# A change to a kernel

A Trainium2 kernel in raw Bass. Each change is traced through the code before it is run; then its result is given, and at the end why.

## The inputs

The reference program's inputs, by name, type and shape:

~~~text
L0_attn_x: float32 [1, 2048, 256]
L0_attn_Wqkv: float32 [256, 768]
L0_attn_Wlr: float32 [256, 12]
L0_attn_Wm: float32 [256, 4]
L0_attn_bm: float32 [4]
L0_attn_Ws: float32 [256, 4]
L0_attn_bs: float32 [4]
L0_attn_Wo: float32 [256, 256]
L0_attn_w0: float32 [4, 64, 64]
L0_attn_w1: float32 [4, 64, 64]
L0_attn_w2: float32 [4, 64, 64]
L0_attn_o_norm_g: float32 [64]
L0_attn_qk_scale: float32 [256, 2]
L0_attn_qk_offset: float32 [256, 2]
L0_ffn_gate_w: float32 [32, 256]
L0_ffn_gate_bias: float32 [32]
L0_ffn_fc1_w: float32 [128, 256]
L0_ffn_fc2_w: float32 [256, 128]
L0_ffn_w1: float32 [32, 128, 128]
L0_ffn_w2: float32 [32, 128, 128]
L0_ffn_shared_up_w: float32 [512, 256]
L0_ffn_shared_down_w: float32 [256, 512]
~~~

## The kernel

This version passes the check below. Parts that the changes do not touch are left out, as marked.

~~~python
import math
from contextlib import ExitStack
import concourse.bass as bass
from concourse import mybir
ALU = mybir.AluOpType
ACT = mybir.ActivationFunctionType
F32 = mybir.dt.float32
I32 = mybir.dt.int32
U32 = mybir.dt.uint32
AX_X = mybir.AxisListType.X
P = 128
D = 256
KT = D // P
HD = 64
NH = 4
G = 2
# ... lines 17 to 36 left out
NS = [(4.0848, -6.8946, 2.927), (3.9505, -6.3029, 2.6377), (3.7418, -5.5913, 2.3037),
      (2.8769, -3.1427, 1.2046), (2.8366, -3.0525, 1.2012)]
NI = len(NS)
LR, MOM, SCL, GATE, SMALL = 0, 12, 16, 20, 52
class Expect:
    def __init__(self, eng, sem, name, first=1, step=1):
        self.eng, self.sem, self.step, self.due = eng, sem, step, first
    def wait(self, skip=0):
        self.eng.wait_ge(self.sem, self.due)
        self.due += self.step + skip
def tiles_of(n):
    return [0] if n == 0 else [t for t in (2 * n - 1, 2 * n) if t < 16]
def build(nc, x, wall_d, rows_d, wo, fast_d, affine_d, fc1T, fc2T, e1T, e2T, upT, downT, ident_d, fixed_d, out):
# ... lines 50 to 59 left out
    with ExitStack() as ctx:
        def sb(name, shape, dtype=F32):
            return ctx.enter_context(nc.sbuf_tensor(name, shape, dtype))
        def bank(name):
            return ctx.enter_context(nc.psum_tensor(name, [P, 512], F32))
        def sem(name):
            return ctx.enter_context(nc.semaphore(name))
# ... lines 67 to 82 left out
        ident = sb("ident", [P, P])
# ... lines 84 to 89 left out
        a_tile = sb("a_tile", [P, NI, 3 * HD])
# ... lines 91 to 95 left out
        Mom = [sb(f"Mom{g}", [P, 3, HD]) for g in range(G)]
        nrm = [sb(f"nrm{g}", [P, 3]) for g in range(G)]
        X = [sb(f"X{g}", [P, 3, HD]) for g in range(G)]
        aX = [sb(f"aX{g}", [P, 3, HD]) for g in range(G)]
        XT = [sb(f"XT{g}", [P, 2, P]) for g in range(G)]
        Am = [sb(f"Am{g}", [P, 3, HD]) for g in range(G)]
        Mp = [sb(f"Mp{g}", [P, 3, HD]) for g in range(G)]
        sq3 = [sb(f"sq3{g}", [P, 3, HD]) for g in range(G)]
        r3 = [sb(f"r3{g}", [P, 6, 3]) for g in range(G)]
# ... lines 105 to 163 left out
        before = sb("before", [P, P])
# ... lines 165 to 182 left out
        CC = [ctx.enter_context(nc.psum_tensor(f"CC{g}", [P, 1024], F32)) for g in range(G)]
        CA = [CC[g][:, 0:512] for g in range(G)]
        CB = [CC[g][:, 512:1024] for g in range(G)]
        M0 = bank("M0")
        M1 = bank("M1")
        HB = bank("HB")
# ... lines 189 to 204 left out
        e_dw, e_G, e_s3, e_ssb, e_sst, e_pw, e_x = (per_group(n) for n in ("dw", "G", "s3", "ssb", "sst", "pw", "X"))
        e_ax, e_t, e_xt, e_am = (per_group(n) for n in ("aX", "turn", "XT", "Am"))
        e_prod, e_mp = (per_group(n) for n in ("product", "Mp"))
        e_up, e_rn, e_wn, e_bd, e_wt, e_WT = (per_group(n) for n in ("upd", "rn", "Wn", "W1BD", "wt", "WT"))
        e_qs, e_gsig, e_gt1, e_gh, e_qo, e_to = (sem(n) for n in ("q_side", "gate_sig", "gt1", "gh", "q_out", "to_copied"))
# ... lines 210 to 224 left out
        e_upm, e_ur, e_us = (sem(n) for n in ("shared_up", "shared_relu", "shared_sq"))
# ... lines 226 to 248 left out
        def _(sp):
            xv = x.rearrange("(t p) d -> p t d", p=P)
            sp.dma_start(x_all[:, 0, :], x[0:P, :]).then_inc(e_x0, 16)
            sp.dma_start(ident[:, :], ident_d[:, :]).then_inc(e_ident, 16)
            for dst, src in ((wall[:, :, :], wall_d[:, :, :]),
                             (rows[:, :], rows_d.partition_broadcast(P))):
                sp.dma_start(dst, src).then_inc(e_const, 16)
            sp.dma_start(x_all[:, 1:5, :], xv[:, 1:5, :]).then_inc(e_x1, 16)
            for dst, src in ((fixed[:, :, :], fixed_d[:, :, :]), (affine[:, :, :], affine_d[:, :, :]),
                             (wo_s[:, :, :], wo.rearrange("(k p) n -> p k n", p=P))):
                sp.dma_start(dst, src).then_inc(e_later, 16)
# ... lines 260 to 308 left out
        def _(pool):
            pool.iota(jrow[:, :], [[1, NJ]], base=0, channel_multiplier=0).then_inc(e_jrow, 1)
            pool.wait_ge(e_init, 1)
            def power(dst, src, expo, n):
                return pool.tensor_tensor(dst, src, expo[:, 0:n], ALU.pow)
# ... lines 314 to 334 left out
                    bass.IndirectOffsetOnAxis(ap=dest_i[:, t, j:j + 1], axis=0)).then_inc(e_gat[t // 8], 16)
            def prep_n8(m):
                pool.wait_ge(e_ss8, m + 1)
                power(r8[:, 1, :], r8[:, 0, :], half, 8).then_inc(e_n8, 1)
            def prep_kl(m):
                pool.wait_ge(e_lr, m + 1)
                for g in range(G):
                    pool.wait_ge(e_dw[g], m)
                kk = qkn[:, D:2 * D].rearrange("p (h c) -> p h c", c=HD)
                vv = sl[:, 2 * D:3 * D].rearrange("p (h c) -> p h c", c=HD)
                for dst, src, n in ((kl0, kk, 0), (kl2, kk, 2), (vl1, vv, 1)):
                    ins = pool.tensor_tensor(dst[:, :, :], src, lr[:, :, n:n + 1].to_broadcast([P, NH, HD]), ALU.mult)
                ins.then_inc(e_kl, 1)
            def window(m):
                pool.wait_ge(e_as, m)
                pool.wait_ge(e_av, m)
                pool.wait_ge(e_rawv, m + 1)
                pool.tensor_copy(akT[:, :, 0, :], akT[:, :, 1, :])
                pool.tensor_copy(vw[:, 0, :], vw[:, 1, :]).then_inc(e_win, 1)
                pool.wait_ge(e_win, 2 * m + 1)
                pool.tensor_copy(vw[:, 1, :], raw[:, 2 * D:3 * D]).then_inc(e_win, 1)
            def restore_mask():
                pool.wait_ge(e_sm, 1)
                pool.wait_ge(e_later, 16 * NLATER)
                pool.tensor_copy(mask[:, 0, :], mask_prev[:, :]).then_inc(e_mask, 1)
            def k_u(i, g):
# ... lines 361 to 367 stand in the diff
                pool.tensor_tensor(aX[g][:, :, :].rearrange("p w c -> p (w c)"),
                                   X[g][:, :, :].rearrange("p w c -> p (w c)"), a_tile[:, it, :],
                                   ALU.mult).then_inc(e_ax[g], 1)
            def row_pow(m, g):
                pool.wait_ge(e_rn[g], m + 1)
                power(r3[g][:, 4, :], r3[g][:, 3, :], half, 3).then_inc(e_pw[g], 1)
            def rms_pow(i):
                pool.wait_ge(e_msq, 2 * i + 2)
                power(r4[:, 1, :], r4[:, 0, :], neghalf, 4).then_inc(e_rms, 1)
            def shared_sq(i):
                pool.wait_ge(e_ur, i + 1)
                pool.tensor_tensor(us[:, :, :], ur[:, :, :], ur[:, :, :], ALU.mult).then_inc(e_us, 1)
            def body(i, last):
                if last:
                    shared_sq(i)
                    rms_pow(i)
                    while moved:
                        moved.pop(0)()
                    return
                m = i + 1
                first = i == 0
                k_u(i, 0)
# ... lines 390 to 396 stand in the diff
                    for n, st in ((5, 1), (6, 4), (7, 6), (8, 8)):
                        fill[st] = fill.get(st, []) + [lambda n=n: prep_rstd(n)]
                for st in range(4 * NI):
                    if st % 4 == 0:
                        for g in range(G):
                            ax(i, g, st // 4)
                    for f in fill.get(st, []):
                        f()
                    if (SCAT_STEP, 6) <= (i, st) and moved:
                        if i > 5:
                            if (i, st) >= GATHER_AT:
                                moved.pop(0)()
                        elif len(moved) > 2 * NT:
                            moved.pop(0)()
                for g in range(G):
                    row_pow(m, g)
            GATHER_AT = (14, 3)
            moved = [lambda n=n: scatter(n) for n in range(2 * NT)] + [lambda n=n: gather(n) for n in range(2 * NT)]
            prep_rstd(0)
            for g in range(G):
                row_pow(0, g)
            prep_n8(0)
            for n in range(1, 5):
                prep_rstd(n)
            window(0)
            prep_kl(0)
# ... lines 423 to 427 left out
        def _(act):
            for g in range(G):
                act.dma_start(Wn[g][:, :, :], fast_d[g]).then_inc(e_ttw, 16)
            for dst, src in ((gf_s[:, :, 0:P], fc1T.rearrange("(k p) n -> p k n", p=P)),
                             (gf_s[:, :, P:P + E], wall_d[:, :, 3 * D + GATE:3 * D + SMALL]),
                             (up_s[:, :, :], upT.rearrange("(k p) n -> p k n", p=P))):
                act.dma_start(dst, src).then_inc(e_ffn_w, 16)
            for dst, src in ((down_s[:, :, :], downT.rearrange("(k p) n -> p k n", p=P)), (fc2_s[:, :], fc2T)):
                act.dma_start(dst, src).then_inc(e_ffn_w, 16)
# ... lines 437 to 445 left out
            def ln_xnT(n):
                act.wait_ge(e_pt, n + 1)
                t = tiles_of(n)
                src = (M0 if n == 0 else HB)[:, 0:len(t) * D]
                a(xnT_all[:, t[0]:t[-1] + 1, :, :].rearrange("p n k c -> p (n k c)"), src, ACT.Copy).then_inc(e_xnT, 1)
# ... lines 451 to 489 left out
            def k_side(i, g):
                act.wait_ge(e_k[g], i + 1)
                a(ks[g][:, 0, :], CB[g][:, 0:P], ACT.Sigmoid)
                a(ks[g][:, 1:3, :].rearrange("p w c -> p (w c)"), CB[g][:, P:3 * P], ACT.Copy).then_inc(e_kc[g], 1)
            def xt(i, g, it):
                act.wait_ge(e_t[g], NI * i + it + 1)
                a(XT[g][:, :, :].rearrange("p w c -> p (w c)"), CA[g][:, 0:2 * P], ACT.Copy).then_inc(e_xt[g], 1)
            def w_T(m, g):
                act.wait_ge(e_wt[g], m + 1)
                for h in range(2):
                    c = slice(h * HD, (h + 1) * HD)
                    ins = a(WT[g][c, :, c], CA[g][0:HD, 0:3 * P].rearrange("p (w c) -> p w c", w=3)[:, :, c], ACT.Copy)
# ... lines 502 to 506 left out
            def q_out(i):
                act.wait_ge(e_qo, i + 1)
                a(to[:, :], M1[:, 0:D], ACT.Copy)
                a(tsq[:, :], M1[:, 0:D], ACT.Square).then_inc(e_to, 1)
            def shared_relu(i):
                act.wait_ge(e_upm, i + 1)
                a(ur[:, :, :].rearrange("p s t -> p (s t)"), M0[:, :], ACT.Relu).then_inc(e_ur, 1)
# ... lines 514 to 548 left out
            def y_slot(i, k):
                y_side(i, k)
                extra(i, k, 0)
            def h_slot(i, k):
                h_relu(i, k)
                extra(i, k, 1)
# ... lines 555 to 562 left out
                a(prT[:, :, :, :].rearrange("p h w k -> p (h w k)"), M1[:, :], ACT.Copy).then_inc(e_prT, 1)
            def comb_T(i):
                act.wait_ge(e_ct, i + 1)
                a(combT[:, :, :].rearrange("p h k -> p (h k)"), M1[:, 0:D], ACT.Copy).then_inc(e_combT, 1)
            def last_yT(n):
                act.wait_ge(e_yt, n + 1)
                a(yT[:, :, :].rearrange("p n c -> p (n c)"), HB[:, 0:2 * P], ACT.Copy).then_inc(e_yT, 1)
            def body(i, last):
                if last:
                    gate_sig(i)
                    shared_relu(i)
                    q_out(i)
                    act.preload_act_table_set("natural_log_exp_and_others")
                    probs(i)
                    probs_T(i)
                    comb_T(i)
                    for n in range(NT // 2):
                        last_yT(n)
                    return
                m = i + 1
                k_side(i, 0)
                k_side(i, 1)
                gate_sig(i)
                y_slot(i, 0)
                h_slot(i, 0)
                def to_exp():
# ... lines 589 to 597 stand in the diff
                        11: [lambda: lr_exp(m)], 12: [lambda: prep_qkT(m)],
                        13: [lambda: probs(i), lambda: h_slot(i, 4)], 14: [lambda: lr_ln(m)],
                        15: [lambda: probs_T(i), to_sigmoid, lambda: y_slot(i, 5)],
                        18: [lambda: comb_T(i)]}
                if i == SORT_STEP:
                    fill[0].append(gate_scores)
                for st in range(4 * NI):
                    if st % 4 == 0:
                        for g in range(G):
                            xt(i, g, st // 4)
                    for f in fill.get(st, []):
                        f()
                h_slot(i, 5)
                y_slot(i, 6)
                h_slot(i, 6)
                for g in range(G):
                    w_T(m, g)
            act.preload_act_table_set("sigmoid_and_others")
            act.wait_ge(e_init, 2)
            ln_xnT(0)
            prep_qk(0)
            prep_v(0)
            prep_small(0)
            prep_sq8(0)
            for g in range(G):
                w_T(0, g)
            prep_vT(0)
            act.preload_act_table_set("natural_log_exp_and_others")
            lr_exp(0)
            prep_qkT(0)
            lr_ln(0)
            act.preload_act_table_set("sigmoid_and_others")
            ln_apply(1)
            body(0, False)
            for i in range(1, LAST):
                body(i, False)
# ... lines 634 to 640 stand in the diff
            d_in = [Expect(pe, e_dgr[g], f"d_in{g}") for g in range(G)]
            wn_in = [Expect(pe, e_wn[g], f"wn_in{g}", first=2) for g in range(G)]
            kl_in = Expect(pe, e_kl, "kl_in")
            pe.wait_ge(e_ident, 16)
            pe.wait_ge(e_init, 2)
            def mm(out_, lhsT, rhs, start=True, stop=True):
                return pe.matmul(out_, lhsT, rhs, start=start, stop=stop)
            def ln_turned(n):
                pe.wait_ge(e_xn, n + 1)
                if n:
                    pe.wait_ge(e_xnT, n)
                for l, t in enumerate(tiles_of(n)):
                    for k in range(KT):
                        ins = pe.transpose((M0 if n == 0 else HB)[:, (l * KT + k) * P:(l * KT + k + 1) * P],
                                           xn[t % 4][:, k * P:(k + 1) * P], ident[:, :])
                ins.then_inc(e_pt, 1)
            def gate_rows(n):
                pe.wait_ge(e_ffn_w, 16 * NFFN)
                pe.wait_ge(e_xnT, n + 2)
                pe.wait_ge(e_gl, n)
                for l in range(2):
                    for k in range(KT):
                        ins = mm(YB[:, l * (P + E):(l + 1) * (P + E)], xnT_all[:, 2 * n + l, k, :], gf_s[:, k, :],
                                 k == 0, k == KT - 1)
                ins.then_inc(e_pre, 1)
            def prefixes():
# ... lines 667 to 687 left out
            def prep_turn_v(m):
                pe.wait_ge(e_slv, m + 1)
                pe.wait_ge(e_rawqk, m + 1)
                for g in range(G):
                    ins = pe.transpose(M0[:, g * P:(g + 1) * P], sl[:, 2 * D + g * P:2 * D + (g + 1) * P], ident[:, :])
                ins.then_inc(e_pnv, 1)
            def prep_turn_qk(m):
                pe.wait_ge(e_qkn, m + 1)
                pe.wait_ge(e_mmc, m + 1)
                for n in range(4):
                    ins = pe.transpose(M1[:, n * P:(n + 1) * P], qkn[:, n * P:(n + 1) * P], ident[:, :])
                ins.then_inc(e_pnqk, 1)
            def k_side(i, g):
                pe.wait_ge(e_qkT, i + 1)
                pe.wait_ge(e_vT, i + 1)
                pe.wait_ge(e_WT[g], i + 1)
                mm(CB[g][:, 0:2 * P], qkT[:, 2 + g, :], WT[g][:, W0:W2 + 1, :].rearrange("p w c -> p (w c)"))
                pe.wait_ge(e_bd[g], i + 1)
                mm(CB[g][:, 2 * P:3 * P], vT[:, g, :], W1BD[g][:, :]).then_inc(e_k[g], 1)
            def grads(i, g):
                if g == 0:
                    kl_in.wait()
                d_in[g].wait()
                for h in range(2):
                    c = slice(h * HD, (h + 1) * HD)
                    mm(CA[g][c, 0:HD], dga[g][:, c], kl0[:, 2 * g + h, :])
                    mm(CA[g][c, HD:2 * HD], dhb[g][:, c], kl2[:, 2 * g + h, :])
                    ins = mm(CA[g][c, 2 * HD:3 * HD], vl1[:, 2 * g + h, :], hid[g][:, c])
                ins.then_inc(e_dw[g], 1)
# ... lines 717 to 732 stand in the diff
                gram(CB[g], high, 1, low)
                gram(CA[g][:, 2 * P:], low, 1, low)
                gram(CA[g][:, 2 * P:], low, 1, high).then_inc(e_prod[g], 1)
            def ns_pair(g, bank_, ready, left, right):
                ready[g].wait()
                for w in range(3):
                    for h in range(2):
                        c = slice(h * HD, (h + 1) * HD)
                        ins = mm(bank_[g][c, w * HD:(w + 1) * HD], left[g][c, w, :], right[g][c, w, :])
                ins.then_inc(e_prod[g], 1)
            def turn_w(m, g):
                if isinstance(m, int):
                    if m == 0:
                        pe.wait_ge(e_ttw, 16 * G)
                    else:
                        pe.wait_ge(e_wn[g], m)
                else:
                    wn_in[g].wait()
                for w in range(3):
                    ins = pe.transpose(CA[g][0:HD, w * P:(w + 1) * P], Wn[g][:, w, :], ident[:, :])
                ins.then_inc(e_wt[g], 1)
            def q_side(i):
                pe.wait_ge(e_ot, i)
                for g in range(G):
                    pe.wait_ge(e_WT[g], i + 1)
# ... lines 758 to 762 left out
            def q_out(i):
                pe.wait_ge(e_gh, i + 1)
                pe.wait_ge(e_aT, i + 1)
                for g in range(G):
                    ins = mm(M1[:, g * P:(g + 1) * P], gh[:, g, :], WT[g][:, W1, :])
                ins.then_inc(e_qo, 1)
            def att_turn(i):
                pe.wait_ge(e_combT, i)
                pe.wait_ge(e_rawqk, i + 1)
                for n in range(4):
                    ins = pe.transpose(M1[:, n * P:(n + 1) * P], raw[:, n * P:(n + 1) * P], ident[:, :])
# ... lines 774 to 784 left out
            def att_turn_p(i, last):
# ... lines 786 to 790 left out
                for h in range(NAH):
                    for w in range(2):
                        n = 2 * h + w
                        ins = pe.transpose(M1[:, n * P:(n + 1) * P], pr[:, h, w, :], ident[:, :])
# ... lines 795 to 801 left out
            def turn_comb(i):
                pe.wait_ge(e_comb, i + 1)
                pe.wait_ge(e_prT, i + 1)
                for k in range(KT):
                    ins = pe.transpose(M1[:, k * P:(k + 1) * P], comb[:, k * P:(k + 1) * P], ident[:, :])
                ins.then_inc(e_ct, 1)
            def shared_up(i, part):
                if part == 0:
                    pe.wait_ge(e_gh, i + 1)
                for c in range(part * SC // 2, (part + 1) * SC // 2):
                    for k in range(KT):
                        ins = mm(M0[:, c * P:(c + 1) * P], up_s[:, k, c * P:(c + 1) * P], xnT_all[:, i, k, :],
                                 k == 0, k == KT - 1)
                if part == 1:
                    ins.then_inc(e_upm, 1)
            def turn_rows(j):
# ... lines 818 to 822 left out
                pe.transpose(YB[:, P:2 * P], xs[b][:, 0:P], ident[:, :]).then_inc(e_xst, 1)
            def h_slot(i, k):
                n = h_unit(i, k)
                if n is not None:
                    j, b = n // HALVES, n // HALVES % RING
                    if n == 0:
                        pe.wait_ge(e_xnT, NL)
                    else:
                        pe.wait_ge(e_hs, 2 * n - 1)
                    if n % HALVES == 0:
                        pe.wait_ge(e_xsT, j + 1)
                        pe.wait_ge(e_tile[b], 32 * (j // RING + 1))
                    for e in range(EU):
                        ins = mm(HB[:, e * P:(e + 1) * P], e1_s[b][:, n % HALVES * EU + e, :], xsT[j % 2][:, :])
                    ins.then_inc(e_h, 1)
                extra(i, k, 1)
            def y_slot(i, k):
                n = y_unit(i, k)
                if n is not None:
                    j, b = n // HALVES, n // HALVES % RING
                    pe.wait_ge(e_hw, n + 1)
                    if n % HALVES == 0:
                        pe.wait_ge(e_yo, j)
                        pe.wait_ge(e_xsT, min(j + 2, NJ))
                    for e in range(EU):
                        first, final = n % HALVES == 0 and e == 0, n % HALVES == HALVES - 1 and e == EU - 1
                        ins = mm(YB[:, 0:P], hb[n % RING][:, e, :], e2_s[b][:, n % HALVES * EU + e, :], first, final)
                    ins.then_inc(e_y, 1)
                j = turn_tile(i, k)
                if j is not None:
                    turn_rows(j)
                extra(i, k, 0)
# ... lines 855 to 861 left out
            def last_turn(n):
                pe.wait_ge(e_ys, n + 1)
                pe.wait_ge(e_yT, n)
                for l in range(2):
                    ins = pe.transpose(HB[:, l * P:(l + 1) * P], ys[:, l, :], ident[:, :])
# ... lines 867 to 882 left out
                    ins = mm(M0[:, 0:D], combT[:, k, :], wo_s[:, k, :], False, k == KT - 1)
                ins.then_inc(e_out, 1)
            def body(i, last):
                if last:
                    q_side(i)
                    att_turn(i)
                    shared_up(i, 0)
                    shared_up(i, 1)
                    q_out(i)
                    att_scores(i, True)
                    att_turn_p(i, True)
                    att_pv(i)
                    turn_comb(i)
                    out_down(i, 0)
                    out_down(i, 1)
                    out_wo(i)
                    for n in range(NT // 2):
                        last_turn(n)
                        last_fc2(n)
                    return
                m = i + 1
                k_side(i, 0)
                k_side(i, 1)
                q_side(i)
                att_turn(i)
                y_slot(i, 0)
# ... lines 909 to 920 stand in the diff
                        11: [lambda: att_scores(i, False)], 12: [lambda: prep_turn_qk(m)],
                        13: [lambda: h_slot(i, 4)],
                        15: [lambda: att_turn_p(i, False), lambda: y_slot(i, 5)], 16: [lambda: att_pv(i)],
                        18: [lambda: turn_comb(i)],
                        19: [lambda: out_down(i, 0), lambda: out_down(i, 1)]}
                if i == SORT_STEP:
                    fill[7] = [prefixes] + fill[7]
# ... lines 928 to 940 stand in the diff
                            ns_pair(g, CB, mp_in, Mp, X)
                    for f in fill.get(st, []):
                        f()
                h_slot(i, 5)
                y_slot(i, 6)
                out_wo(i)
                h_slot(i, 6)
                turn_w(m, 0)
                turn_w(m, 1)
            ln_turned(0)
            for g in range(G):
                turn_w(0, g)
            pe.wait_ge(e_const, 16 * NCONST)
            prep_qk(0)
            prep_qk_more(0)
            prep_v(0)
            prep_mom(0)
            prep_turn_v(0)
            prep_turn_qk(0)
            pe.wait_ge(e_ffn_w, 16 * NFFN)
            pe.wait_ge(e_later, 16 * NLATER)
            body(0, False)
            for i in range(1, LAST):
                body(i, False)
            body(LAST, True)
        @block.vector
        def _(dve):
# ... lines 968 to 970 left out
            for it in range(NI):
                nc.vector.memset(a_tile[:, it, :], NS[it][0])
# ... lines 973 to 976 left out
            for g in range(G):
                nc.vector.memset(Mom[g][:, :, :], 0.0)
# ... lines 979 to 981 left out
            rt = Expect(dve, e_rt, "route_step")
# ... lines 983 to 1024 left out
            def prep_qkn(m):
# ... lines 1026 to 1032 left out
                nc.vector.tensor_tensor(heads(qkn[:, :], 8), heads(sl[:, 0:2 * D], 8),
                                        r8[:, 3, :].unsqueeze(2).to_broadcast([P, 8, HD]), ALU.mult).then_inc(e_qkn, 1)
# ... lines 1035 to 1061 left out
            def k_side(i):
                tt, stt = nc.vector.tensor_tensor, nc.vector.scalar_tensor_tensor
                sg, hbm, dhi = ([ks[g][:, n, :] for g in range(G)] for n in range(3))
                def silu(g):
                    dve.wait_ge(e_kc[g], i + 1)
                    tt(kt[g][:, 0, :], CB[g][:, 0:P], sg[g], ALU.mult).then_inc(e_kd[g], 1)
# ... lines 1068 to 1074 left out
                    dve.wait_ge(e_kd[g], 3 * i + 3)
                    dve.wait_ge(e_ku[g], i + 1)
                    tt(dga[g][:, :], kt[g][:, 2, :], kt[g][:, 3, :], ALU.mult).then_inc(e_dgr[g], 1)
                def hidden(g):
                    tt(hid[g][:, :], kt[g][:, 0, :], hbm[g], ALU.mult)
                def dhidden(g):
                    tt(dhb[g][:, :], kt[g][:, 0, :], dhi[g], ALU.mult)
                for step, g in ((silu, 0), (slope, 0), (hidden, 0), (silu, 1), (derivative, 0), (dhidden, 0), (slope, 1),
                                (through, 0), (hidden, 1), (derivative, 1), (dhidden, 1), (through, 1)):
                    step(g)
            def grad(i):
                flat = "p w c -> p (w c)"
                for g in range(G):
                    dve.wait_ge(e_dw[g], i + 1)
                    nc.vector.scalar_tensor_tensor(Mom[g][:, :, :].rearrange(flat), Mom[g][:, :, :].rearrange(flat),
                                                   mmc[:, g:g + 1], CA[g][:, 0:3 * HD], ALU.mult, ALU.add).then_inc(e_G[g], 1)
                for g in range(G):
                    dve.wait_ge(e_G[g], i + 1)
                    nc.vector.tensor_tensor(sq3[g][:, :, :], Mom[g][:, :, :], Mom[g][:, :, :], ALU.mult).then_inc(e_s3[g], 1)
                for g in range(G):
                    dve.wait_ge(e_s3[g], 2 * i + 1)
                    nc.vector.tensor_reduce(r3[g][:, 0, :], sq3[g][:, :, :], AX_X, ALU.add).then_inc(e_s3[g], 1)
            def sum_copy(i, g):
                dve.wait_ge(e_ssb[g], i + 1)
                nc.vector.tensor_copy(r3[g][:, 1, :], CB[g][:, 0:3]).then_inc(e_sst[g], 1)
            def x_first(i):
# ... lines 1101 to 1115 stand in the diff
                nc.vector.scalar_tensor_tensor(Mp[g][:, :, :].rearrange("p w c -> p (w c)"),
                                               Am[g][:, :, :].rearrange("p w c -> p (w c)"), b / c, CA[g][:, 0:3 * HD],
                                               ALU.mult, ALU.add).then_inc(e_mp[g], 1)
            def ns_x(i, g, it):
                dve.wait_ge(e_prod[g], 3 * NI * i + 3 * it + 3)
                dve.wait_ge(e_ax[g], NI * i + it + 1)
                nc.vector.scalar_tensor_tensor(X[g][:, :, :].rearrange("p w c -> p (w c)"), CB[g][:, 0:3 * HD], NS[it][2],
                                               aX[g][:, :, :].rearrange("p w c -> p (w c)"), ALU.mult, ALU.add)\
                    .then_inc(e_x[g], 1)
            def row_sums(m, g):
                nc.vector.tensor_tensor(sq3[g][:, :, :], Wn[g][:, :, :], Wn[g][:, :, :], ALU.mult).then_inc(e_up[g], 1)
                dve.wait_ge(e_up[g], 5 * m + 1)
                nc.vector.tensor_reduce(r3[g][:, 3, :], sq3[g][:, :, :], AX_X, ALU.add).then_inc(e_rn[g], 1)
            def update(i, g):
                dve.wait_ge(e_x[g], (NI + 1) * i + NI + 1)
                nc.vector.tensor_tensor(Wn[g][:, :, :], Wn[g][:, :, :], X[g][:, :, :], ALU.add).then_inc(e_up[g], 1)
                dve.wait_ge(e_up[g], 5 * i + 5)
                row_sums(i + 1, g)
            def renorm(m):
                for g in range(G):
                    dve.wait_ge(e_pw[g], 2 * m + 1)
                    nc.vector.tensor_scalar(r3[g][:, 4, :], r3[g][:, 4, :], 1e-5, None, ALU.add).then_inc(e_up[g], 1)
                    dve.wait_ge(e_up[g], 5 * m + 2)
                    nc.vector.reciprocal(r3[g][:, 5, :], r3[g][:, 4, :]).then_inc(e_up[g], 1)
                    dve.wait_ge(e_up[g], 5 * m + 3)
                    nc.vector.tensor_tensor(r3[g][:, 5, :], r3[g][:, 5, :], nrm[g][:, :], ALU.mult).then_inc(e_up[g], 1)
                    dve.wait_ge(e_up[g], 5 * m + 4)
                    nc.vector.tensor_tensor(Wn[g][:, :, :], Wn[g][:, :, :],
                                            r3[g][:, 5, :].unsqueeze(2).to_broadcast([P, 3, HD]), ALU.mult).then_inc(e_wn[g], 1)
# ... lines 1145 to 1158 left out
            def q_ms(i):
                dve.wait_ge(e_to, i + 1)
                nc.vector.tensor_reduce(r4[:, 0, :], heads(tsq[:, :], NH), AX_X, ALU.add).then_inc(e_msq, 1)
                dve.wait_ge(e_msq, 2 * i + 1)
                nc.vector.tensor_scalar(r4[:, 0, :], r4[:, 0, :], 1.0 / HD, 1e-5, ALU.mult, ALU.add).then_inc(e_msq, 1)
            def q_norm(i):
                nc.vector.tensor_tensor(r4[:, 2, :], z[:, SCL:GATE], sgs[:, SCL - MOM:GATE - MOM], ALU.mult).then_inc(e_tf, 1)
                dve.wait_ge(e_tf, 3 * i + 1)
                dve.wait_ge(e_rms, i + 1)
                nc.vector.tensor_tensor(r4[:, 3, :], r4[:, 2, :], r4[:, 1, :], ALU.mult).then_inc(e_tf, 1)
                dve.wait_ge(e_tf, 3 * i + 2)
                nc.vector.tensor_tensor(heads(tt1[:, :], NH), heads(to[:, :], NH),
                                        r4[:, 3, :].unsqueeze(2).to_broadcast([P, NH, HD]), ALU.mult).then_inc(e_tf, 1)
                dve.wait_ge(e_tf, 3 * i + 3)
                nc.vector.tensor_tensor(heads(ttt[:, :], NH), heads(tt1[:, :], NH),
                                        og_s[:, :].unsqueeze(1).to_broadcast([P, NH, HD]), ALU.mult).then_inc(e_ttt, 1)
            def att_scale(i):
                dve.wait_ge(e_at, i + 1)
                dve.wait_ge(e_win, 2 * i + 1)
                for c, dst in ((0, [aqT[:, h, :] for h in range(NAH)]), (1, [akT[:, h, 1, :] for h in range(NAH)])):
                    for h in range(NAH):
                        n = 2 * c + h
                        ins = nc.vector.tensor_scalar(dst[h], M1[:, n * P:(n + 1) * P], affine[:, h, c:c + 1],
                                                      affine[:, h, 2 + c:3 + c], ALU.mult, ALU.add)
                ins.then_inc(e_aT, 1)
            def att_mask(i):
# ... lines 1185 to 1187 left out
                nc.vector.tensor_tensor(sm[:, :, :, :].rearrange("p h w k -> p h (w k)"), heads(M0[:, :], NAH),
                                        mask[:, :, :].rearrange("p w k -> p (w k)").unsqueeze(1)
                                        .to_broadcast([P, NAH, 2 * P]), ALU.add).then_inc(e_sm, 1)
# ... lines 1191 to 1196 left out
            def att_out(i):
# ... lines 1198 to 1201 left out
                nc.vector.tensor_tensor(heads(att[:, :], NAH), heads(M0[:, 0:D], NAH),
                                        r2[:, 3, :].unsqueeze(2).to_broadcast([P, NAH, P]), ALU.mult).then_inc(e_at2, 1)
# ... lines 1204 to 1206 left out
            def route():
                tt, ts, stt = nc.vector.tensor_tensor, nc.vector.tensor_scalar, nc.vector.scalar_tensor_tensor
                def biased():
                    dve.wait_ge(e_scores, 1)
                    return tt(sbias[:, :, :], sc[:, :, :], gb[:, :].unsqueeze(1).to_broadcast([P, NT, E]), ALU.add)
# ... lines 1212 to 1220 left out
                def beaten():
                    for n in range(NG):
                        if n + 1 < NG:
                            ins = tt(beat[:, :, n, n + 1:NG], gs[:, :, n:n + 1].to_broadcast([P, NT, NG - 1 - n]),
                                     gs[:, :, n + 1:NG], ALU.is_ge)
                        if n:
                            ins = tt(beat[:, :, n, 0:n], gs[:, :, n:n + 1].to_broadcast([P, NT, n]), gs[:, :, 0:n], ALU.is_gt)
# ... lines 1228 to 1234 left out
                def masked():
                    return stt(msk[:, :, :].rearrange("p t (g c) -> p (t g) c", g=NG),
                               pen[:, :, :].rearrange("p t g -> p (t g)").unsqueeze(2).to_broadcast([P, NT * NG, EPG]), -NEG,
# ... lines 1238 to 1256 left out
                def weights():
                    return stt(cw[:, :, :], csel[:, :, :], ROUTED_SCALE, csum[:, 1, :].unsqueeze(2).to_broadcast([P, NT, E]),
# ... lines 1259 to 1265 left out
                def doubling(n):
                    def run():
                        by = 1 << n
                        src, dst = pre[n % 2], pre[1 - n % 2]
                        nc.vector.tensor_copy(dst[:, 1:1 + by, :], src[:, 1:1 + by, :])
                        return tt(dst[:, 1 + by:NT + 1, :], src[:, 1 + by:NT + 1, :], src[:, 1:NT + 1 - by, :], ALU.add)
                    return run
                def enough():
                    dve.wait_ge(e_jrow, 2)
                    return tt(many[:, :, :], pre[0][:, NT, :].unsqueeze(2).to_broadcast([P, NG, NT]),
                              jrow_p[:, :].unsqueeze(1).to_broadcast([P, NG, NT]), ALU.is_gt)
# ... lines 1277 to 1286 left out
                def owners():
                    return tt(late[:, :, :], tg[:, 1, 0:NG - 1].unsqueeze(1).to_broadcast([P, NJ, NG - 1]),
                              jrow_f[:, :].unsqueeze(2).to_broadcast([P, NJ, NG - 1]), ALU.is_le)
# ... lines 1290 to 1297 left out
                def placed():
                    return tt(slot[:, 1, :, :], slot[:, 0, :, :], tg[:, 3, :].unsqueeze(1).to_broadcast([P, NT, NG]), ALU.add)
                def own():
                    return tt(slot[:, 0, :, :], slot[:, 1, :, :], sel[:, :, :], ALU.mult)
                def high():
                    nc.vector.tensor_reduce(dest[:, 2, :], slot[:, 0, :, :], AX_X, ALU.add)
                    return nc.vector.tensor_reduce(dest[:, 0, :], slot[:, 0, :, :], AX_X, ALU.max)
                def low():
                    tt(which[:, 0, :, :], slot[:, 0, :, :], dest[:, 0, :].unsqueeze(2).to_broadcast([P, NT, NG]), ALU.is_equal)
# ... lines 1307 to 1310 left out
                def picked(j):
                    def run():
                        return tt(cpick[:, :, :, :].rearrange("p t g c -> p (t g) c"),
                                  cw[:, :, :].rearrange("p t (g c) -> p (t g) c", g=NG),
                                  which[:, j, :, :].rearrange("p t g -> p (t g)").unsqueeze(2).to_broadcast([P, NT * NG, EPG]),
# ... lines 1316 to 1323 left out
                def after(step):
                    def run():
                        rt.wait()
                        step().then_inc(e_rt, 1)
                    return run
                rest = [group_best(0), group_best(1), group_best(2), group_best(3), group_sum, beaten, group_wins, selected, penalty, masked,
# ... lines 1330 to 1332 left out
                        rank, placed, own, high, low, indices,
                        chosen_sum, inverse, weights, picked(0), summed(0), picked(1), summed(1)]
                return [lambda: biased().then_inc(e_rt, 1)] + [after(step) for step in rest]
            def h_weight(i, k):
                n = h_unit(i, k)
                if n is None:
                    return
                j, b = n // HALVES, n // HALVES % RING
                dve.wait_ge(e_hs, 2 * n + 2)
                if n % HALVES == 0:
                    dve.wait_ge(e_gate[b], 32 * (j // RING + 1))
                c = n % HALVES * EU
                gate = cwb[b][:, :].rearrange("p (e t) -> p e t", e=EPG)[:, c:c + EU, :]
                nc.vector.tensor_tensor(hb[n % RING][:, :, :], hb[n % RING][:, :, :], gate, ALU.mult).then_inc(e_hw, 1)
# ... lines 1347 to 1356 left out
                if n >= 2:
                    dve.wait_ge(e_stored[n % 2], 16 * (n // 2))
                nc.vector.tensor_tensor(fin[n % 2][:, :, :], YB[:, :].rearrange("p (n c) -> p n c", n=2), x_all[:, 2 * n:2 * n + 2, :],
                                        ALU.add).then_inc(e_fin, 1)
            def total(i):
                dve.wait_ge(e_out, i + 1)
                nc.vector.tensor_tensor(x_all[:, i, :], M0[:, 0:D], x_all[:, i, :], ALU.add).then_inc(e_ot, 1)
            def body(i, last):
                if last:
                    q_gate(i)
                    att_scale(i)
                    q_ms(i)
                    att_mask(i)
                    att_max(i)
                    q_norm(i)
                    att_out(i)
                    total(i)
                    last_sum(0)
                    for n in range(NT // 2):
                        if n + 1 < NT // 2:
                            last_sum(n + 1)
                        last_out(n)
                    return
                m = i + 1
                k_side(i)
                q_gate(i)
# ... lines 1383 to 1392 stand in the diff
                        11: [lambda: h_weight(i, 3)], 12: [lambda: att_mask(i)], 13: [lambda: att_max(i)],
                        14: [lambda: lr_b(m)], 15: [lambda: h_weight(i, 4)], 16: [lambda: lr_c(m)],
                        17: [lambda: att_out(i)]}
                if i == 0:
                    for n, st in ((5, 0), (6, 2), (7, 4), (8, 6)):
                        fill[st] = fill.get(st, []) + [lambda n=n: ln_stats(n)]
                    for n, st in ((5, 2), (6, 4), (7, 6), (8, 8)):
# ... lines 1400 to 1406 stand in the diff
                        if routing and (i, st) >= (SORT_STEP, 1):
                            routing.pop(0)()
                    for f in fill.get(st, []):
                        f()
                renorm(m)
                w_bd(m)
                h_weight(i, 5)
                h_weight(i, 6)
                total(i)
            dve.wait_ge(e_init, 2)
            ln_stats(0)
            ln_first()
            dve.wait_ge(e_ttw, 16 * G)
            for g in range(G):
                row_sums(0, g)
            for g in range(G):
                dve.wait_ge(e_pw[g], 1)
                nc.vector.tensor_copy(nrm[g][:, :], r3[g][:, 4, :]).then_inc(e_up[g], 3)
            w_bd(0)
            dve.wait_ge(e_const, 16 * NCONST)
            prep_z(0)
            prep_silu_qk(0)
            prep_silu_v(0)
            prep_ss8(0)
            lr_a(0)
            prep_mean(0)
# ... lines 1433 to 1453 left out
def kernel(**inputs):
# ... lines 1455 to 1466 left out
    arrays = {
# ... lines 1468 to 1472 left out
        "ident": np.eye(P, dtype=np.float32), "fixed": fixed.astype(np.float32),
# ... lines 1474 to 1481 left out
~~~

## The check

Each version is built for the chip and then run in the instruction-level simulator with its race detector on. The run must end, and the outputs must be finite and agree with the reference within bounds. A version can fail by a data race, a semaphore race, a deadlock, NaN or inf, wrong values, a read of memory that it has not written, or a refusal by the build. The simulator fills memory that was never written with NaN and refuses most reads of bytes that still belong to an earlier tile. The race detector takes semaphore waits and drains, with what follows from them, as order. Queue order serves between TensorE's matmuls and transposes, except in the row-tile case below; on another engine it does not order a compute instruction's write after an earlier compute instruction's read, whatever the distance. It also counts as data races, when nothing orders them, two engines on one PSUM bank and 32-partition quadrant, reads included; two matmuls from different row tiles of one tiling mode into one bank and quadrant; and two Pool instructions in which different Q7 cores both read or both write the same 16 partitions, the cores being counted from each operand's start partition. A wait on an engine's compute instruction covers its earlier compute instructions. Most reads of SBUF or PSUM bytes last written under another tensor's name are refused, padding included.

## Change 1, to the kernel above

~~~diff
--- before.py
+++ after.py
@@ -361,7 +361,7 @@
                 pool.wait_ge(e_kc[g], i + 1)
                 pool.tensor_tensor(kt[g][:, 3, :], ks[g][:, 1, :], ks[g][:, 2, :], ALU.mult).then_inc(e_ku[g], 1)
             def ss_pow(i, g):
-                pool.wait_ge(e_sst[g], 3 * i + 1)
+                pool.wait_ge(e_sst[g], 4 * i + 1)
                 power(r3[g][:, 2, :], r3[g][:, 1, :], half, 3).then_inc(e_pw[g], 1)
             def ax(i, g, it):
                 pool.wait_ge(e_x[g], (NI + 1) * i + it + 1)
@@ -390,7 +390,7 @@
                 k_u(i, 1)
                 for g in range(G):
                     ss_pow(i, g)
-                fill = {0: [lambda: shared_sq(i)], 3: [lambda: rms_pow(i)], 9: [lambda: prep_n8(m)],
+                fill = {0: [lambda: shared_sq(i)], 5: [lambda: rms_pow(i)], 9: [lambda: prep_n8(m)],
                         16: [lambda: window(m)], 17: [lambda: prep_kl(m)]}
                 if first:
                     fill[13] = [restore_mask]
@@ -589,9 +589,7 @@
                     act.preload_act_table_set("natural_log_exp_and_others")
                 def to_sigmoid():
                     act.preload_act_table_set("sigmoid_and_others")
-                shared_relu(i)
-                y_slot(i, 1)
-                fill = {0: [lambda: h_slot(i, 1)], 1: [lambda: y_slot(i, 2)], 2: [lambda: q_out(i)], 3: [lambda: h_slot(i, 2)],
+                fill = {0: [], 1: [lambda: shared_relu(i), lambda: y_slot(i, 1), lambda: h_slot(i, 1), lambda: y_slot(i, 2)], 2: [lambda: h_slot(i, 2)], 3: [lambda: q_out(i)],
                         5: [lambda: prep_qk(m)], 6: [lambda: prep_v(m)], 7: [lambda: y_slot(i, 3), lambda: prep_small(m)],
                         8: [lambda: prep_sq8(m)], 9: [lambda: prep_vT(m), lambda: h_slot(i, 3), to_exp],
                         10: [lambda: y_slot(i, 4)],
@@ -634,7 +632,6 @@
             body(LAST, True)
         @block.tensor
         def _(pe):
-            x_turn = [Expect(pe, e_x[g], f"x_turn{g}") for g in range(G)]
             xt_in = [Expect(pe, e_xt[g], f"xt_in{g}") for g in range(G)]
             am_in = [Expect(pe, e_am[g], f"am_in{g}") for g in range(G)]
             mp_in = [Expect(pe, e_mp[g], f"mp_in{g}") for g in range(G)]
@@ -717,16 +714,30 @@
             def sums(i, g):
                 pe.wait_ge(e_s3[g], 2 * i + 2)
                 mm(CB[g][:, 0:3], bdones[:, :], r3[g][:, 0, :]).then_inc(e_ssb[g], 1)
-            def ns_turn(g, last_step):
-                x_turn[g].wait(skip=1 if last_step else 0)
-                pe.transpose(CA[g][0:HD, 0:P], X[g][:, 0, :], ident[:, :])
-                pe.transpose(CA[g][:, P:2 * P], X[g][:, 1:3, :].rearrange("p w c -> p (w c)"), ident[:, :])\
+            def ns_turn(i, g, it):
+                if it == 0:
+                    pe.wait_ge(e_G[g], i + 1)
+                    src = Mom[g]
+                else:
+                    pe.wait_ge(e_x[g], (NI + 1) * i + it + 1)
+                    src = X[g]
+                pe.transpose(CA[g][0:HD, 0:P], src[:, 0, :], ident[:, :])
+                pe.transpose(CA[g][:, P:2 * P], src[:, 1:3, :].rearrange("p w c -> p (w c)"), ident[:, :])\
                     .then_inc(e_t[g], 1)
-            def ns_gram(g):
+            def ns_gram(i, g, it):
                 xt_in[g].wait()
                 low, high = slice(0, HD), slice(HD, P)
                 def gram(out_, rows, n, c):
                     return mm(out_[c, 0:HD], XT[g][rows, n, c], XT[g][rows, n, c])
+                if it == 0:
+                    gram(CA[g], low, 0, low)
+                    gram(CA[g], low, 0, high)
+                    gram(CA[g][:, 2 * P:], low, 1, low)
+                    gram(CA[g][:, 2 * P:], low, 1, high)
+                    pe.wait_ge(e_sst[g], 4 * i + 1)
+                    gram(CB[g], high, 1, high)
+                    gram(CB[g], high, 1, low).then_inc(e_prod[g], 1)
+                    return
                 gram(CA[g], low, 0, low)
                 gram(CB[g], high, 1, high)
                 gram(CA[g], low, 0, high)
@@ -909,12 +920,9 @@
                 grads(i, 0)
                 grads(i, 1)
                 h_slot(i, 0)
-                shared_up(i, 0)
-                sums(i, 0)
-                sums(i, 1)
-                shared_up(i, 1)
-                y_slot(i, 1)
-                fill = {2: [lambda: q_out(i)], 3: [lambda: h_slot(i, 2)],
+                fill = {0: [lambda: shared_up(i, 0), lambda: sums(i, 0), lambda: sums(i, 1)],
+                        1: [lambda: shared_up(i, 1), lambda: y_slot(i, 1), lambda: h_slot(i, 1), lambda: y_slot(i, 2)],
+                        2: [lambda: h_slot(i, 2)], 3: [lambda: q_out(i)],
                         4: [lambda: prep_qk(m)], 5: [lambda: prep_qk_more(m)], 6: [lambda: prep_v(m)],
                         7: [lambda: y_slot(i, 3)], 8: [lambda: prep_mom(m)],
                         9: [lambda: prep_turn_v(m), lambda: h_slot(i, 3)], 10: [lambda: y_slot(i, 4)],
@@ -928,13 +936,9 @@
                 for st in range(4 * NI):
                     for g in range(G):
                         if st % 4 == 0:
-                            ns_turn(g, st // 4 == NI - 1)
-                            if st == 0 and g == 0:
-                                h_slot(i, 1)
+                            ns_turn(i, g, st // 4)
                         elif st % 4 == 1:
-                            ns_gram(g)
-                            if st == 1 and g == 0:
-                                y_slot(i, 2)
+                            ns_gram(i, g, st // 4)
                         elif st % 4 == 2:
                             ns_pair(g, CA, am_in, Am, Am)
                         else:
@@ -1101,15 +1105,22 @@
                 for g in range(G):
                     dve.wait_ge(e_pw[g], 2 * i + 2)
                     nc.vector.tensor_scalar(r3[g][:, 2, :], r3[g][:, 2, :], 1e-7, None, ALU.add).then_inc(e_sst[g], 1)
-                    dve.wait_ge(e_sst[g], 3 * i + 2)
+                    dve.wait_ge(e_sst[g], 4 * i + 2)
                     nc.vector.reciprocal(r3[g][:, 1, :], r3[g][:, 2, :]).then_inc(e_sst[g], 1)
-                    dve.wait_ge(e_sst[g], 3 * i + 3)
+                    dve.wait_ge(e_sst[g], 4 * i + 3)
+                    nc.vector.tensor_tensor(r3[g][:, 0, :], r3[g][:, 1, :], r3[g][:, 1, :], ALU.mult).then_inc(e_sst[g], 1)
+                    dve.wait_ge(e_sst[g], 4 * i + 4)
+                    ns_a(i, g, 0)
                     nc.vector.tensor_tensor(X[g][:, :, :], Mom[g][:, :, :],
                                             r3[g][:, 1, :].unsqueeze(2).to_broadcast([P, 3, HD]), ALU.mult).then_inc(e_x[g], 1)
             def ns_a(i, g, it):
                 dve.wait_ge(e_prod[g], 3 * NI * i + 3 * it + 1)
-                nc.vector.tensor_copy(Am[g][:, :, :], CC[g][:, 0:6 * P].rearrange("p (w c) -> p w c", w=3)[:, :, 0:HD])\
-                    .then_inc(e_am[g], 1)
+                product = CC[g][:, 0:6 * P].rearrange("p (w c) -> p w c", w=3)[:, :, 0:HD]
+                if it == 0:
+                    nc.vector.tensor_tensor(Am[g][:, :, :], product, r3[g][:, 0, :].unsqueeze(2).to_broadcast([P, 3, HD]),
+                                            ALU.mult).then_inc(e_am[g], 1)
+                else:
+                    nc.vector.tensor_copy(Am[g][:, :, :], product).then_inc(e_am[g], 1)
             def ns_m(i, g, it):
                 _, b, c = NS[it]
                 dve.wait_ge(e_prod[g], 3 * NI * i + 3 * it + 2)
@@ -1383,10 +1394,11 @@
                 grad(i)
                 sum_copy(i, 0)
                 sum_copy(i, 1)
+                h_weight(i, 0)
                 x_first(i)
-                fill = {0: [lambda: h_weight(i, 0), lambda: att_scale(i)], 2: [lambda: h_weight(i, 1)],
-                        3: [lambda: q_ms(i)],
-                        5: [lambda: q_norm(i)], 6: [lambda: h_weight(i, 2)],
+                fill = {0: [lambda: att_scale(i)], 2: [lambda: h_weight(i, 1)],
+                        4: [lambda: q_ms(i)],
+                        6: [lambda: q_norm(i), lambda: h_weight(i, 2)],
                         7: [lambda: prep_silu_qk(m), lambda: prep_z(m)],
                         8: [lambda: prep_silu_v(m), lambda: prep_ss8(m)], 9: [lambda: prep_mean(m)],
                         10: [lambda: lr_a(m), lambda: prep_qkn(m)],
@@ -1400,7 +1412,7 @@
                         fill[st] = [lambda n=n: ln_shift(n)] + fill.get(st, [])
                 for st in range(4 * NI):
                     for g in range(G):
-                        if st % 4:
+                        if st % 4 and st != 1:
                             (ns_a, ns_m, ns_x)[st % 4 - 1](i, g, st // 4)
                         if st == 4 * NI - 1:
                             update(i, g)
~~~

### Trace

1. The diff, hunk by hunk.
   - Pool `ss_pow` waits `e_sst` at 4i+1 instead of 3i+1. `rms_pow` moves from stage 3 to 5.
   - Act: `shared_relu` and slots y1, h1, y2 go to stage 1. h2 goes to 2 and `q_out` to 3, and `fill[0]` is now empty.
   - PE: `x_turn` is dropped. `ns_turn` reads `Mom` when it==0. `ns_gram` gets an it==0 order with a wait on `e_sst`.
   - PE fill: `shared_up` and `sums` move into stages 0 and 1 (M0, CB); h2 and `q_out` swap.
   - DVE `x_first`: a fourth `e_sst` increment writes `r3[:,0,:]`, and `ns_a(i,g,0)` runs before X is written. `ns_a` scales at it 0.
   - DVE fill: `h_weight(i,0)` before `x_first`, `q_ms` at 4, `q_norm` at 6, stage 1 skipped.

2. `e_sst` counts per step: `sum_copy` 1, the add of 1e-7 2, the reciprocal 3, the square 4. For i=0 the waits are 1, 2, 3, 4; for i=1 they are 5, 6, 7, 8; for i=7, 29 to 32. All the increments are on DVE and chained by waits or `e_pw`. `ss_pow` and the PE wait at 4i+1 are met only by `sum_copy`. The count agrees.

3. Are the `e_x` thresholds right? Per step, `x_first` gives 1 and `ns_x` gives NI=5, six in all. `ns_turn` at it=1 waits 6i+2, which is `ns_x` of it 0; at it=4 it waits 6i+5, `ns_x` of it 3. `update` waits 6i+6. `e_t` is still one per turn, so `xt` at 5i+it+1 holds. Closed.

4. Does the first turn read `Mom` safely and overwrite CA safely? It waits `e_G[g] >= i+1`, raised by the instruction that reads CA columns 0:192 and writes `Mom`. That closes both. Rows 64:128 of CA columns 0:128, which `xt` copies, were written by `grads`. The next write of `Mom` waits `e_dw`, incremented by later PE work.

5. Does the first gram hit `sum_copy` in CB? CA matmuls come first, after `xt_in`. Then `pe.wait_ge(e_sst[g], 4 * i + 1)` precedes both CB matmuls, so `CB[g][:, 0:3]` has been read. Low rows write only CA and high rows only CB, so no two row tiles share a bank. One `e_prod` increment on the last matmul covers the others.

6. Are the values right? `product` takes CC columns 0, 256 and 512, each 64 wide: w=0, w=1 (low of the second turn), w=2 (high, in CB). X is Mom times r, and r comes through `bdones`, whose name and use give one norm per head block. The gram contracts the 64 columns inside one head, so scaling by r squared gives the same gram. The operand `r3[:,0,:]` is broadcast over 64 columns; one input is PSUM and one SBUF, legal on VectorE.

7. `r3[:,0,:]` hazards: PE read it in `sums`, and `sum_copy` waited `e_ssb`. `ns_a` waits 4i+4 for the new value. X is written after `ns_a` but before `e_mp`; the pair Mp·X waits `mp_in`, which covers it. Pool `ax` waits `e_x`. The previous step's reads of X by PE, Pool and DVE lie behind `e_prod`, `e_ax` and `e_up`.

8. Deadlock, stages 0 and 1. PE turns both groups, then `shared_up(i,0)` needs `e_gh`, made from work before `grad`. `sums` follows, DVE copies both, `ns_gram(0)` and `ns_gram(1)` proceed. DVE needs `h_weight(i,0)` first, whose `e_hs` comes from Act h0, ahead of the loop. Then `x_first` needs `e_pw` (Pool, after k_u) and `e_prod`. No cycle.

9. y2 on PE sits before stage 2. Could it need `h_weight(i,1)`, at DVE stage 2? In the passing version y2 stood before the second gram, while that weight already came after products of stage 2; it would have hung. So it needs at most `h_weight(i,0)`, now issued earlier. The relative order of y and h slots is unchanged on both engines.

10. Pool stage 0: `shared_sq` waits for `shared_relu`, Act stage 1, after PE `shared_up(i,1)` in stage 1. Both `ax` calls precede it and need only `x_first`. `q_out` runs at PE 3 and Act 3, `q_ms` at DVE 4, `rms_pow` at Pool 5, `q_norm` at DVE 6: increasing. For i=0, `ln_shift(6)` at DVE 4 needs Pool 4; `ln_shift(7)` at 6 needs Pool 6, after `rms_pow`, whose source is DVE 4. No cycle.

11. `h_slot(i,2)` moved from 3 to 2. An `extra` there could wait on a DVE fill of stage 4, which would now hang; one waiting on stage 2 (`ln_shift(5)`) would not, since the PE pairs that DVE stage 2 needs are already issued, and Pool's `prep_rstd(5)` at stage 1 stands behind `shared_sq`, whose `shared_relu` Act runs at stage 1, before h2. The body of `extra` and its mapping are left out.

12. M1: `q_out` waits `e_aT` before overwriting what `att_scale` reads. Act reads it at stage 3, before its `xt` of stage 4, and PE `xt_in` at stage 5 precedes `prep_v` at 6.

13. M0: `shared_relu` now follows the Act `xt` of stage 0, so the `xt_in` of PE stage 1 no longer covers its read. Does anything cover it before `prep_qk(m)` at PE stage 4, if that writes M0? With an active expert unit, h2 waits `e_hs` from h1, after the relu. Without one, in a trip after the first, DVE's `e_x` does not carry it, because `ax` of it 0 precedes `shared_sq`. There only `prep_qk`'s own wait would, and that body is left out. Neighbours such as `att_turn` (`e_combT`), `q_side` (`e_ot`) and `prep_turn_v` (`e_rawqk`) carry explicit waits for the reader of their bank. No printed line shows a fault.

14. `gate_scores` now runs at Act stage 0 ahead of y1 and h1. Its inputs' last `extra` is unseen. A dictionary entry 0 exists, so `append` works.

15. Shared activations: `us` is rewritten after `e_ur`, which follows `e_upm`, after PE's earlier `out_down`. `z` read in `q_norm` at 6 precedes `prep_z` at 7 with the `e_tf` wait between.

16. Weighing: counts, banks and algebra of the new first iteration close. The riskiest visible access is the first gram into CB, closed by the `e_sst` wait on PE. Remaining risk is a possible M0 race at `prep_qk`, or a hang through `extra`, both in unseen lines. The forecast is a pass.

Verdict before the run: it passes the check (chance of passing: 77 in 100).

### Result

The version passed the check. It also gave the right result on a Trainium2 chip.

## Why change 1 passed

A near version deadlocked:

~~~text
DeadlockException: Deadlock detected!
simulate(): machine quiescent with 61 timeline(s) still parked — deadlock:
  core 0 I-10448: parked on SemWait { wait: SyncWait { sync_type: semaphore, id: 113, ant_name: Some("rstd"), wait_mode: sem_ge_imm, wait_value: Some(7), wait_reg: None }, receive_overhead_ns: 7 }
  core 0 I-2009: parked on SemWait { wait: SyncWait { sync_type: semaphore, id: 119, ant_name: Some("v_projected"), wait_mode: sem_ge_imm, wait_value: Some(2), wait_reg: None }, receive_overhead_ns: 4 }
[cut]
~~~

From that version to this one (the hunks that bear on the fault; 4 others are left out):

~~~diff
--- before.py
+++ after.py
@@ -391,5 +391,5 @@
                 for g in range(G):
                     ss_pow(i, g)
-                fill = {0: [lambda: shared_sq(i)], 4: [lambda: rms_pow(i)], 9: [lambda: prep_n8(m)],
+                fill = {0: [lambda: shared_sq(i)], 5: [lambda: rms_pow(i)], 9: [lambda: prep_n8(m)],
                         16: [lambda: window(m)], 17: [lambda: prep_kl(m)]}
                 if first:
~~~

The easiest place to break was the order of the layer-norm fills against the moved query norm in the first trip. For i == 0, Vector stage 4 is `[ln_shift(6)]` and then `q_ms(0)`, because `ln_shift` is put in front. On Pool, `prep_rstd(6)` is appended at stage 4.

In the near version, Pool stage 4 was `rms_pow(0)` and then `prep_rstd(6)`. `rms_pow(0)` waits for `e_msq` at 2, which only `q_ms(0)` raises. `q_ms(0)` stands behind `ln_shift(6)`, which needs the seventh `rstd`, and that comes from `prep_rstd(6)` behind `rms_pow(0)`. The message shows a wait on `rstd` for 7, matching n = 6. The wait on `v_projected` for 2 is likely prep work of m = 1, stuck downstream.

The line `5: [lambda: rms_pow(i)]` puts `prep_rstd(6)` ahead of it. Stages 4, 5 and 6 for `q_ms`, `rms_pow` and `q_norm` then run forward, and `prep_rstd(7)` at Pool 6 needs nothing later. The rule, that each engine issues its queue in order and a wait blocks what follows, rests on the code and the message.

The new early gram is kept right by `pe.wait_ge(e_sst[g], 4 * i + 1)` before its writes to CB.

The trace in hindsight. The forecast was right. Step 10 decided it: it placed `ln_shift(6)` against Pool stage 4 and `rms_pow` behind `q_ms`, the exact cycle of the near version. Steps 2, 3 and 5 close the new counts and the bank order; their numbers recount correctly. Steps 11, 13 and 14 rested on left-out bodies (`extra`, `prep_qk`, the slot mapping). The pass settles the hang doubt of step 11 and, for the checker, the M0 doubt of step 13 and the input doubt of step 14. The trace named no definite second fault.

To carry over. When a stage in a per-engine fill table moves, write out each engine's list at that stage for the special first trip, noting which entries are put in front and which are appended, and follow the waits across the engines for a cycle.
